# A change to a kernel

A Trainium2 kernel in raw Bass. Each change is traced through the code before it is run; then its result is given, and at the end why.

## The inputs

From the reference program:

~~~python
kernel_name = 'mk_xattn_ffn_d1_seqx_r4_8d5bec'
~~~

The reference program's inputs, by name, type and shape:

~~~text
x: float32 [64, 128, 256]
ctx_768: float32 [64, 128, 192]
L0_xattn_Wq: float32 [256, 1024]
L0_xattn_Wk: float32 [192, 1024]
L0_xattn_Wv: float32 [192, 1024]
L0_xattn_Wo: float32 [1024, 256]
L0_xattn_bo: float32 [256]
L0_xattn_q_down: float32 [256, 32]
L0_xattn_q_up: float32 [32, 1024]
L0_xattn_q_alpha: float32 [1]
L0_xattn_k_down: float32 [192, 32]
L0_xattn_k_up: float32 [32, 1024]
L0_xattn_k_alpha: float32 [1]
L0_xattn_v_down: float32 [192, 32]
L0_xattn_v_up: float32 [32, 1024]
L0_xattn_v_alpha: float32 [1]
L0_xattn_o_down: float32 [1024, 32]
L0_xattn_o_up: float32 [32, 256]
L0_xattn_o_alpha: float32 [1]
L0_xattn_Wk_ipa: float32 [192, 1024]
L0_xattn_Wv_ipa: float32 [192, 1024]
L0_ffn_w1: float32 [1024, 256]
L0_ffn_conv_w: float32 [1024, 1, 3]
L0_ffn_conv_b: float32 [1024]
L0_ffn_w2: float32 [256, 1024]
~~~

## The kernel

This version passes the check below. Parts that the changes do not touch are left out, as marked.

~~~python
from contextlib import ExitStack
import concourse.bass as bass
from concourse import mybir
F32 = mybir.dt.float32
F32R = mybir.dt.float32r
BF16 = mybir.dt.bfloat16
ALU = mybir.AluOpType
ACT = mybir.ActivationFunctionType
AX = mybir.AxisListType
P = 128
SEQS, TOK, DM = 64, 128, 256
CD = 192
CH = CD // 2
HEADS, DH = 16, 64
ID = HEADS * DH
RANK = 32
IPA = 4
ORG = TOK - IPA
HID = 1024
NB = 4
GROUPS = SEQS // NB
T = NB * TOK
PAIRS = HEADS // 2
QUADS = HEADS // 4
CHUNKS = QUADS * NB
HALVES = 2 * CHUNKS
CT = HID // P
LN_EPS = 1e-5
CLIP = 1e-5
MAGIC = 12582912.0
UNITS = 2 + 6 * QUADS
U_Q, U_K, U_V = (0, 3), (1, 4), (2, 5)
N_STATS, N_VAR, N_POW, N_NORM = 0, 5, 6, 7
N_XT = 8
N_CIN = 7
N_CSPLIT = 8
N_KI = 10
N_Q, N_K, N_V = (10, 14), (11, 15), (13, 16)
N_QUAD = (0, 8, 15, 23)
TERNARY = 5
TERNARY_SUM = TERNARY + 4
M_FIN = 2
M_SCALE = 1
EARLY_HALVES = N_XT + 2
M_X2 = (4, 7)
M_STATS = 7
M_POW, M_NORM = 9, 9
M_QT, M_BC1 = 13, 14
M_F1 = 15
M_TILE = (0, 1, 2, 4, 5, 6, 8, 9)
M_LAG = (1, 1, 2, 3, 3)
M_HOFF = 4
M_HMAX = M_F1 + M_TILE[-1] + M_HOFF
# ... lines 54 to 56 left out
M_COPY = M_Q2 + 2
L_X2, L_NORM, L_QT, L_F2 = (4, 5), 7, 13, M_HMAX + 8
Q2_PLACE = (0, 0, 1, 1)
FINISH_HALVES = M_F2[1] + M_FIN + 1
class At:
    def __init__(self, off, reg=None, lo=None, hi=None):
        self.off, self.reg = off, reg
        self.lo, self.hi = (off, off) if reg is None else (lo, hi)
    def shift(self, k):
        return At(self.off + k, self.reg, self.lo + k, self.hi + k)
    def exists(self, first=0):
        return self.lo >= first and self.hi < GROUPS
    def count(self, per, k):
        return per * self.off + k if self.reg is None else self.reg * per + (per * self.off + k)
def chunk_at(g, s):
    return (g.shift(-1), s + CHUNKS) if s < 0 else (g, s)
def quad_at(n):
    return N_QUAD.index(n) if n in N_QUAD else None
def is_last(g):
    return g.reg is None and g.off == GROUPS - 1
def is_drain(g):
    return g.reg is None and g.off == GROUPS
def tile_at(n):
    return M_TILE.index(n) if n in M_TILE else -1
def need(eng, sem, value):
    if isinstance(value, int) and value <= 0:
        return
    eng.wait_ge(sem, value)
def run_groups(eng, steps):
    for g in (0, 1):
        for n in range(HALVES):
            steps(At(g), n)
    with eng.Fori(2, GROUPS - 1) as reg:
        for n in range(HALVES):
            steps(At(0, reg, 2, GROUPS - 2), n)
    for g in (GROUPS - 1, GROUPS, GROUPS + 1):
        for n in range(HALVES):
            steps(At(g), n)
def program(nc, x, ctxT, cipaT, Wq, Wk, Wv, Wo, bo, q_downT, q_up, k_downT, k_up, v_downT, v_up, o_downT, o_up,
            alphas, Wk_ipa, Wv_ipa, w1T, conv_w, conv_b, w2T, out):
    with ExitStack() as ctx:
        def sb(name, shape, dt=F32):
            return ctx.enter_context(nc.sbuf_tensor(name, shape, dt))
        def sem(name):
            return ctx.enter_context(nc.semaphore(name))
        WQ = [sb(f"WQ{i}", [P, 2, ID], F32R) for i in "hl"]
        WK = [sb(f"WK{i}", [P, ID], F32R) for i in "hl"]
        WKR = [sb(f"WKR{i}", [P, ID], F32R) for i in "hl"]
        WV = [sb(f"WV{i}", [P, ID], F32R) for i in "hl"]
        WVR = [sb(f"WVR{i}", [P, ID], F32R) for i in "hl"]
        WO = [sb(f"WO{i}", [P, PAIRS, DM], F32R) for i in "hl"]
        W1 = sb("W1", [P, 2, HID], BF16)
        W2 = sb("W2", [P, CT, DM], BF16)
        BO = sb("BO", [P, DM])
        CW = sb("CW", [P, CT, 3])
        CB = sb("CB", [P, CT])
        WD = sb("WD", [P, 2])
        IDF = sb("IDF", [P, P])
        IDB = sb("IDB", [P, P], BF16)
        ONES = sb("ONES", [P, 1])
        HALF = sb("HALF", [P, NB])
        XIN = sb("XIN", [P, NB, DM])
        CRAW = sb("CRAW", [P, T])
        RRAW = sb("RRAW", [P, T])
        KI = RRAW[:, 0:PAIRS * NB * IPA].rearrange("p (k n) -> p k n", k=PAIRS)
        XT = [sb(f"XT{i}", [P, 2, T], F32R) for i in "hl"]
        CTH = [sb(f"CT{i}", [P, T], F32R) for i in "hl"]
        CTR = sb("CTR", [P, T], F32R)
        QM = sb("QM", [P, PAIRS, 2, T])
        KT = sb("KT", [P, PAIRS, NB, TOK])
        V = sb("V", [P, NB, ID])
        SM = [sb(f"SM{i}", [P, 4, TOK]) for i in range(2)]
        PT = sb("PT", [P, 4, TOK])
        OT = [[sb(f"OT{i}{c}", [P, 2, TOK], F32R) for c in range(2)] for i in "hl"]
        OF = sb("OF", [P, 2, TOK])
        MX = [sb(f"MX{i}", [P, 8]) for i in range(2)]
        SU = [sb(f"SU{i}", [P, 8]) for i in range(2)]
        RC = [sb(f"RC{i}", [P, 8]) for i in range(2)]
        XRES = sb("XRES", [P, NB, DM])
        X2 = sb("X2", [P, NB, DM])
        Q1T = sb("Q1T", [P, 2, T], BF16)
        BC = sb("BC", [P, T])
        GBS = sb("GBS", [P, 4, NB, TOK])
        GB = [GBS[:, i] for i in range(4)]
        HP = sb("HP", [P, CT // 2, T, 2])
        BS = [sb(f"BS{i}", [P, NB, 6]) for i in range(2)]
        MV = [sb(f"MV{i}", [P, NB, 2]) for i in range(2)]
        VE = [sb(f"VE{i}", [P, NB]) for i in range(2)]
        RS = [sb(f"RS{i}", [P, NB]) for i in range(2)]
        AM = [sb(f"AM{i}", [P, NB]) for i in range(2)]
        AR = [sb(f"AR{i}", [P, NB]) for i in range(2)]
        AS = [sb(f"AS{i}", [P, NB]) for i in range(2)]
        AD = [sb(f"AD{i}", [P, NB]) for i in range(2)]
        SMALL = sb("SMALL", [P, 8])
        IDLE = sb("IDLE", [P, 2 + QUADS])
        HT = [HP[:, j // 2, :, j % 2] for j in range(CT)]
        h_flat = HP[:].rearrange("p k t i -> p (k t i)")
        h_rows = h_flat.rearrange("p (j t) -> p j t", j=CT)
        gb_flat = GBS[:].rearrange("p i b t -> p (i b t)")
        XN2 = gb_flat[:, 2 * T:4 * T].rearrange("p (b d) -> p b d", d=DM)
        Q1 = gb_flat[:, T:2 * T].bitcast(BF16).rearrange("p (b d) -> p b d", d=DM)
        Q2 = [h_rows[:, j, 0:T // 2].bitcast(BF16) for j in range(CT)]
        OUTT = h_rows[:, 0:NB, T // 2:T]
        HM = GB[1]
        PS = ctx.enter_context(nc.psum_tensor("PS", [P, 8, 512], F32))
        psS = PS[:, 0, :].rearrange("p (h k) -> p h k", h=4)
        psT = PS[:, 1, :].rearrange("p (h k) -> p h k", h=4)
        psO = PS[:, 2, 0:2 * TOK].rearrange("p (a k) -> p a k", a=2)
        psY = [PS[:, 3 + i, :].rearrange("p (b d) -> p b d", b=2) for i in range(2)]
        psU = [PS[:, 5 + i, :] for i in range(2)]
        psF = PS[:, 7, :]
        F1_BANKS = [PS[:, i, :] for i in (5, 0, 1, 2, 7)]
        last_q1t, last_bc = PS[:, 6, :], PS[:, 3, :]
        last_f2 = [PS[:, c, :] for c in range(2)]
        last_xn2 = XIN
        last_q1 = CRAW[:].bitcast(BF16).rearrange("p (b d) -> p b d", d=DM)
        consts, ident = sem("consts"), sem("ident")
        small_in = [sem(f"small_in{i}") for i in range(3)]
        w_in = [sem(f"w_in{i}") for i in range(6)]
        du_full, du_used = sem("du_full"), sem("du_used")
        wsum, wsum_all, wscale = sem("wsum"), sem("wsum_all"), sem("wscale")
        w_high, w_low, wv_low = sem("w_high"), sem("w_low"), sem("wv_low")
        padded = sem("padded")
        wq_steps = sem("wq_steps")
        kv_full, kv_used, ipa_out = sem("kv_full"), sem("kv_used"), sem("ipa_out")
        zeroed = sem("zeroed")
        x_in, c_in = sem("x_in"), sem("c_in")
        ln1_stats, ln1_mv, ln1_var, ln1_rstd, ln1_done = (sem(n) for n in ("ln1_stats", "ln1_mv", "ln1_var", "ln1_rstd", "ln1_done"))
        unit_full = sem("unit_full")
        unit_free = [sem(f"unit_free{i}") for i in range(2)]
        xt_high = sem("xt_high")
        c_high = sem("c_high")
        c_split = sem("c_split")
        ki_in = sem("ki_in")
        kipa_in = sem("kipa_in")
        vipa_in = [sem(f"vipa_in{q}") for q in range(QUADS)]
        s_full, max_done, sub_done, exp_done, sum_done, rec_done, p_done = (
            sem(n) for n in ("s_full", "max_done", "sub_done", "exp_done", "sum_done", "rec_done", "p_done"))
        s_used = sem("s_used")
        t_full, pt_done, o_full, ot_high, ot_done, y_done = (
# ... lines 197 to 202 left out
        q1t_full, q1t_done, bc_full, bc_done = (sem(n) for n in ("q1t_full", "q1t_done", "bc_full", "bc_done"))
        f1_full, g_done, t1_done, t2_done, t3_done, th_done, h_done = (
            sem(n) for n in ("f1_full", "g_done", "t1_done", "t2_done", "t3_done", "th_done", "h_done"))
        hm_done, ht_full = sem("hm_done"), sem("ht_full")
        q2_scaled = sem("q2_scaled")
        q2_done = sem("q2_done")
        copy_done = sem("copy_done")
        f2_full, fin_done = sem("f2_full"), sem("fin_done")
        out_done = sem("out_done")
        vipa_dram = nc.dram_tensor("v_ipa_rows", [SEQS * IPA, ID], F32, kind="Internal").ap()
        kipa_dram = nc.dram_tensor("k_ipa_columns", [GROUPS, P, PAIRS * NB * IPA], F32, kind="Internal").ap()
# ... lines 214 to 237 left out
        DU_O = len(du)
        DU_N = DU_O + 4
# ... lines 240 to 244 left out
        LORA_O, FIRST_K, FIRST_V = N_V[1], N_K[0], N_V[0]
        block = ctx.enter_context(nc.Block())
        @block.sync
        def _(sp):
            def seqs(t, g):
                v = t.rearrange("(g b) t d -> g t b d", b=NB)
                return v[g.off if g.reg is None else g.reg + g.off]
            def project(g, n):
                if n == 0:
                    need(sp, unit_full, g.count(UNITS, 2 - UNITS))
                    sp.dma_start(XIN[:], seqs(x, g)).then_inc(x_in, 16)
                if n == N_CIN:
                    need(sp, kipa_in, g.count(QUADS, 0))
                    i = g.off if g.reg is None else g.reg + g.off
                    sp.dma_start(CRAW[:], ctxT[i][0:P, :]).then_inc(c_in, 16)
                    sp.dma_start(RRAW[0:64, :], ctxT[i][P:CD, :]).then_inc(c_in, 16)
                    sp.dma_start(RRAW[64:128, :], ctxT[i][P:CD, :]).then_inc(c_in, 16)
                if n == N_KI:
                    sp.wait_ge(c_split, g.count(1, 1))
                    i = g.off if g.reg is None else g.reg + g.off
                    sp.dma_start(RRAW[:, 0:PAIRS * NB * IPA], kipa_dram[i]).then_inc(ki_in, 16)
                q = quad_at(n - N_K[0])
                if q is not None:
                    need(sp, o_full, g.count(CHUNKS, 4 * q + NB - CHUNKS))
                    rows_of = vipa_dram.rearrange("(g b j) n -> g j b n", b=NB, j=IPA)
                    i = g.off if g.reg is None else g.reg + g.off
                    sp.dma_start(V[ORG:TOK, :, 256 * q:256 * q + 256],
                                 rows_of[i][:, :, 256 * q:256 * q + 256]).then_inc(vipa_in[q], 16)
            def attend(g, n):
                if n == 12 and g.exists():
                    need(sp, x2_done, g.count(2, 0))
                    sp.dma_start(XRES[:], seqs(x, g)).then_inc(xres_in, 16)
            def finish(g, n):
                if is_last(g) and n == FINISH_HALVES - 1:
                    for c in range(2):
                        sp.wait_ge(fin_done, g.count(2, c + 1))
                        sp.dma_start(seqs(out, g)[:, 2 * c:2 * c + 2, :], OUTT[:, 2 * c:2 * c + 2, :]).then_inc(out_done, 16)
                elif n == FINISH_HALVES - 1:
                    sp.wait_ge(fin_done, g.count(2, 2))
                    sp.dma_start(seqs(out, g), OUTT).then_inc(out_done, 16)
            def ipa_weights(t, tr, src, i):
                sp.dma_start(t[0:CH, :], src[0:CH, :]).then_inc(w_in[i], 16)
                sp.dma_start(tr[0:CH, :], src[CH:CD, :]).then_inc(w_in[i], 16)
# ... lines 288 to 298 left out
            sp.wait_ge(padded, 3)
            for t, src in ((SMALL[:, 0:4], alphas.broadcast_to([P, 4])), (q_dn_t[0:RANK, :], q_downT), (q_up_t[0:RANK, :], q_up)):
                sp.dma_start(t, src).then_inc(small_in[0], 16)
            for t, src in ((k_dn_t[0:RANK, 0:CD], k_downT), (v_dn_t[0:RANK, 0:CD], v_downT),
# ... lines 303 to 306 left out
            for t, src in ((o_dn_t[0:RANK, :], o_downT), (o_up_t[0:RANK, :], o_up),
                           (BO[:], bo.broadcast_to([P, DM])), (CW[:], conv_w), (CB[:], conv_b)):
                sp.dma_start(t, src).then_inc(small_in[2], 16)
            sp.wait_ge(kv_used, 12)
# ... lines 311 to 317 left out
            def steps(g, n):
                attend(g, n)
                if g.exists():
                    project(g, n + HALVES)
                if g.shift(1).exists(1):
                    project(g.shift(1), n)
                if g.shift(-2).exists():
                    finish(g.shift(-2), n + HALVES)
                if g.shift(-1).exists():
                    finish(g.shift(-1), n)
            run_groups(sp, steps)
            sp.wait_ge(out_done, 16 * (GROUPS + 1))
        @block.tensor
        def _(pe):
            mm = pe.matmul
            def unit(g, u):
                need(pe, unit_free[u % 2], g.count(UNITS // 2, u // 2))
                return psU[u % 2]
            def project(g, n):
                if n == N_XT:
                    pe.wait_ge(ln1_done, g.count(1, 1))
                    for k in range(2):
                        bank = unit(g, k)
                        for b in range(NB):
                            m = pe.transpose(bank[:, TOK * b:TOK * b + TOK], XIN[:, b, P * k:P * k + P], IDF[:])
                        m.then_inc(unit_full, 1)
                for a in range(2):
                    q = quad_at(n - N_Q[a])
                    if q is not None:
                        tile = 2 * q + a
                        if tile == 0:
                            pe.wait_ge(unit_free[1], g.count(UNITS // 2, 1))
                        bank = unit(g, 2 + 6 * q + U_Q[a])
                        parts = [(w, xt, k) for k in range(2) for w, xt in ((0, 0), (0, 1), (1, 0))]
                        for i, (w, xt, k) in enumerate(parts):
                            m = mm(bank, WQ[w][:, k, P * tile:P * tile + P], XT[xt][:, k, :], start=(i == 0), stop=(i == 5))
                        m.then_inc(unit_full, 1)
                    q = quad_at(n - N_K[a])
                    if q is not None:
                        tile = slice(P * (2 * q + a), P * (2 * q + a) + P)
                        pe.wait_ge(c_split, g.count(1, 1))
                        bank = unit(g, 2 + 6 * q + U_K[a])
                        parts = [(WK[0], CTH[0]), (WK[0], CTH[1]), (WK[1], CTH[0]), (WKR[0], CTR), (WKR[1], CTR)]
                        for i, (w, c) in enumerate(parts):
                            m = mm(bank, w[:, tile], c[:], start=(i == 0), stop=(i == 4))
                        m.then_inc(unit_full, 1)
                    q = quad_at(n - N_V[a])
                    if q is not None:
                        bank = unit(g, 2 + 6 * q + U_V[a])
                        cols = slice(256 * q, 256 * q + 256)
                        parts = [(CTH[0], WV[0]), (CTH[1], WV[0]), (CTH[0], WV[1]), (CTR, WVR[0]), (CTR, WVR[1])]
                        for b in range(2):
                            tok = slice(TOK * (2 * a + b), TOK * (2 * a + b) + TOK)
                            for i, (c, w) in enumerate(parts):
                                m = mm(bank[:, 256 * b:256 * b + 256], c[:, tok], w[:, cols], start=(i == 0), stop=(i == 4))
                        m.then_inc(unit_full, 1)
            def p_v(g, s):
                gc, c = chunk_at(g, s - 3)
                if gc.exists():
                    q, b = divmod(c, NB)
                    pe.wait_ge(pt_done, gc.count(CHUNKS, c + 1))
                    need(pe, ot_high, gc.count(CHUNKS, c))
                    if b == 0:
                        u = 2 + 6 * q
# ... lines 382 to 389 left out
            def transpose_p(g, s):
                gc, c = chunk_at(g, s - 2)
                if gc.exists():
                    pe.wait_ge(p_done, gc.count(CHUNKS, c + 1))
                    for h in range(4):
                        m = pe.transpose(psT[:, h, :], SM[c % 2][:, h, :], IDF[:])
                    m.then_inc(t_full, 1)
            def scores(g, s):
                if g.exists():
                    q, b = divmod(s, NB)
                    if b == 0:
                        u = 2 + 6 * q
                        pe.wait_ge(unit_free[0], g.count(UNITS // 2, (u + U_K[1]) // 2 + 1))
                        pe.wait_ge(unit_free[1], g.count(UNITS // 2, (u + U_Q[1]) // 2 + 1))
                        pe.wait_ge(kipa_in, g.count(QUADS, q + 1))
                    need(pe, s_used, g.count(CHUNKS, s))
                    for h in range(4):
# ... lines 407 to 422 left out
            def finish_last(g, n):
                if n == L_QT:
# ... lines 425 to 434 left out
                    m.then_inc(q1t_full, 1)
                j = tile_at(n - M_F1)
                if 0 <= j < CT:
                    if j == 0:
# ... lines 439 to 444 left out
                    if j >= len(F1_BANKS):
                        pe.wait_ge(g_done, g.count(CT, j + 1 - len(F1_BANKS)))
                    for k in range(2):
                        m = mm(F1_BANKS[j % len(F1_BANKS)], W1[:, k, P * j:P * j + P], Q1T[:, k, :], start=(k == 0), stop=(k == 1))
# ... lines 449 to 469 left out
            def finish(g, n):
# ... lines 471 to 473 left out
                if n == M_QT:
                    pe.wait_ge(q1_done, g.count(1, 1))
                    need(pe, fin_done, g.count(2, 0))
                    bank = psF.bitcast(BF16).rearrange("p (k b t) -> p k b t", k=2, b=NB)
                    for k in range(2):
# ... lines 479 to 481 left out
                if n == M_BC1:
# ... lines 483 to 486 left out
                    m.then_inc(bc_full, 1)
                j = tile_at(n - M_F1)
                if 0 <= j < CT:
                    if j == 0:
                        pe.wait_ge(bc_done, g.count(1, 1))
                    else:
                        pe.wait_ge(g_done, g.count(CT, j))
                    for k in range(2):
                        m = mm(psF, W1[:, k, P * j:P * j + P], Q1T[:, k, :], start=(k == 0), stop=(k == 1))
# ... lines 496 to 518 left out
            def lora_product(i):
                need(pe, du_used, i - 4)
                if i == 0:
                    pe.wait_ge(small_in[0], 3 * 16)
# ... lines 523 to 535 left out
            def ipa_product(i):
                need(pe, kv_used, i - 2)
                bank = PS[:, i % 3, :]
                if i < PAIRS:
                    mm(bank[:, 0:256], wki_raw[0:CH, P * i:P * i + P], ci_t[0:CH, :], start=True, stop=False)
                    mm(bank[:, 0:256], wkir_raw[0:CH, P * i:P * i + P], cir_t[0:CH, :], start=False, stop=True).then_inc(kv_full, 1)
                else:
                    a, c = divmod(i - PAIRS, 2)
                    mm(bank, ci_t[0:CH, P * a:P * a + P], wvi_raw[0:CH, 512 * c:512 * c + 512], start=True, stop=False)
                    mm(bank, cir_t[0:CH, P * a:P * a + P], wvir_raw[0:CH, 512 * c:512 * c + 512], start=False, stop=True).then_inc(kv_full, 1)
# ... lines 546 to 568 left out
            def ternary(g, n):
                if g.off == 0 and n == TERNARY_SUM:
                    pe.wait_ge(wsum, 2)
                    mm(psF[:, 0:2], ONES[:].broadcast_to([P, P]), SMALL[:, 4:6], start=True, stop=True).then_inc(wsum_all, 1)
                if g.off == 1 and n == 0:
                    pe.wait_ge(wscale, 4)
# ... lines 575 to 595 left out
        def _(act):
            def project(g, n):
                if n == N_CSPLIT:
                    act.wait_ge(c_in, g.count(48, 48))
                    need(act, unit_full, g.count(UNITS, 0))
                    act.activation(CTH[0][:], CRAW[:], ACT.Identity)
                    act.activation(CTR[:], RRAW[:], ACT.Identity).then_inc(c_high, 1)
                if n == N_XT:
                    for k in range(2):
                        act.wait_ge(unit_full, g.count(UNITS, k + 1))
                        act.activation(XT[0][:, k, :], psU[k], ACT.Identity).then_inc(xt_high, 1)
                for a in range(2):
                    q = quad_at(n - N_Q[a] - 1)
                    if q is not None:
                        u = 2 + 6 * q + U_Q[a]
                        act.wait_ge(unit_full, g.count(UNITS, u + 1))
                        act.activation(QM[0:64, 2 * q + a, 0, :], psU[u % 2][0:64, :], ACT.Identity)
                        act.activation(QM[64:128, 2 * q + a, 1, :], psU[u % 2][64:128, :], ACT.Identity).then_inc(unit_free[u % 2], 1)
                    q = quad_at(n - N_K[a] - 1)
                    if q is not None:
                        u = 2 + 6 * q + U_K[a]
                        act.wait_ge(unit_full, g.count(UNITS, u + 1))
                        act.activation(KT[:, 2 * q + a, :, 0:ORG], psU[u % 2].rearrange("p (b t) -> p b t", b=NB)[:, :, 0:ORG],
                                       ACT.Identity).then_inc(unit_free[u % 2], 1)
                q = quad_at(n - N_V[1] - 1)
                if q is not None:
                    u = 2 + 6 * q + U_V[1]
                    act.wait_ge(unit_full, g.count(UNITS, u + 1))
                    act.activation(V[0:ORG, 2:4, 256 * q:256 * q + 256],
                                   psU[u % 2][0:ORG, :].rearrange("p (b n) -> p b n", b=2), ACT.Identity).then_inc(unit_free[u % 2], 1)
            def transposed_copy(g, s):
                gc, c = chunk_at(g, s - 2)
                if gc.exists():
                    act.wait_ge(t_full, gc.count(CHUNKS, c + 1))
                    act.activation(PT[:], psT, ACT.Identity).then_inc(pt_done, 1)
            def output_copies(g, s):
                gc, c = chunk_at(g, s - 3)
                if gc.exists():
                    act.wait_ge(o_full, gc.count(CHUNKS, c + 1))
                    act.activation(OT[0][c % 2][:], psO, ACT.Identity)
                    need(act, ot_done, gc.count(CHUNKS, c))
                    act.activation(OF[:], psO, ACT.Identity).then_inc(ot_high, 1)
            def exponentials(g, s):
                if g.exists():
                    act.wait_ge(sub_done, g.count(CHUNKS, s + 1))
                    for h in range(4):
                        m = act.activation(SM[s % 2][:, h, 0:ORG], psS[:, h, 0:ORG], ACT.Exp, bias=MX[s % 2][:, h:h + 1],
                                           accum_out=SU[s % 2][:, h:h + 1])
                    m.then_inc(s_used, 1)
                    act.activation(SM[s % 2][:, :, ORG:TOK], SM[s % 2][:, :, ORG:TOK], ACT.Exp).then_inc(exp_done, 1)
            def finish(g, n):
                if n == L_QT and is_last(g):
                    act.wait_ge(bc_full, g.count(2, 1))
                    need(act, g_done, g.count(CT, 0))
                    act.activation(BC[:], last_bc, ACT.Identity).then_inc(bc_done, 1)
                if n == M_QT + 1:
                    act.wait_ge(q1t_full, g.count(1, 1))
                    bank = last_q1t if is_last(g) else psF
                    act.activation(Q1T[:].rearrange("p k t -> p (k t)"), bank.bitcast(BF16), ACT.Identity).then_inc(q1t_done, 1)
                if n == M_COPY:
                    act.wait_ge(q2_done, g.count(CT, NB))
                    act.activation(OUTT, X2[:], ACT.Identity).then_inc(copy_done, 1)
                if n == M_BC1 + 1 and not is_last(g):
                    act.wait_ge(bc_full, g.count(2, 1))
                    need(act, g_done, g.count(CT, 0))
                    act.activation(BC[:], psF, ACT.Identity).then_inc(bc_done, 1)
                j = tile_at(n - M_F1 - M_LAG[0])
                if 0 <= j < CT:
                    act.wait_ge(g_done, g.count(CT, j + 1))
                    if j < NB:
                        need(act, out_done, g.count(16, 0))
                    act.activation(HT[j].rearrange("p (b t) -> p b t", b=NB), GB[j % 4], ACT.Identity,
                                   bias=CB[:, j:j + 1], scale=CW[:, j, 1:2]).then_inc(t1_done, 1)
                j = tile_at(n - M_F1 - M_LAG[3])
                if 0 <= j < CT:
                    act.wait_ge(t3_done, g.count(CT, j + 1))
                    act.activation(GB[j % 4], HT[j].rearrange("p (b t) -> p b t", b=NB), ACT.Tanh,
                                   scale=0.5).then_inc(th_done, 1)
            def high_part(i):
                raw, high, _, factor = splits[i]
                act.wait_ge(du_used, du_of_split[i])
                act.activation(high, raw, ACT.Identity, scale=factor).then_inc(w_high, 1)
            def ipa_copy(i):
                act.wait_ge(kv_full, i + 1)
                bank = PS[:, i % 3, :]
                if i < PAIRS:
                    act.activation(ki_all[:, :, i, :], bank[:, 0:256].rearrange("p (g n) -> p g n", g=GROUPS), ACT.Identity).then_inc(kv_used, 1)
                else:
                    a, c = divmod(i - PAIRS, 2)
                    act.activation(vi_t[:, a, 512 * c:512 * c + 512], bank, ACT.Identity).then_inc(kv_used, 1)
            for n in range(N_XT):
                project(At(0), n)
            for i in range(PAIRS):
                ipa_copy(i)
            for n in range(N_XT, EARLY_HALVES):
                project(At(0), n)
            for i in range(PAIRS, 12):
                ipa_copy(i)
            for i in range(6):
                high_part(i)
            act.wait_ge(w_low, 4)
            act.wait_ge(wv_low, 2)
            for n in range(EARLY_HALVES, HALVES):
                project(At(0), n)
                if n == LORA_O + 1:
                    high_part(6)
                    high_part(7)
            act.wait_ge(small_in[2], 5 * 16)
            def steps(g, n):
                if is_drain(g) and n == 3:
                    output_copies(g, 2)
                if n % 2 == 0:
                    if not (is_drain(g) and n == 4):
                        output_copies(g, n // 2)
                    transposed_copy(g, n // 2)
                if g.exists():
                    project(g, n + HALVES)
                if g.shift(1).exists(1):
# ... lines 714 to 722 left out
        def _(dve):
            dve.memset(ONES[:], 1.0)
            dve.memset(HALF[:], -0.5).then_inc(consts, 1)
            def variance(g, i, stats_sem, mv_sem, var_sem):
                dve.wait_ge(stats_sem, g.count(1, 1))
                dve.memset(IDLE[:, i:i + 1], 0.0)
                for b in range(NB):
                    m = dve.bn_aggr(MV[i][:, b, :], BS[i][:, b, :])
                m.then_inc(mv_sem, 1)
                dve.wait_ge(mv_sem, g.count(1, 1))
                dve.tensor_scalar(VE[i][:], MV[i][:, :, 1], LN_EPS, None, ALU.add).then_inc(var_sem, 1)
            def normalise(i, dst, src):
                for b in range(NB):
                    m = dve.tensor_scalar(dst[:, b, :], src[:, b, :], MV[i][:, b, 0:1], RS[i][:, b:b + 1],
                                          ALU.subtract, ALU.mult)
                return m
            def scales(g, i, clip, levels, worth):
                step = lambda k: dve.wait_ge(quant[i], g.count(3, k))
                step(1)
                dve.tensor_scalar(AM[i][:], AR[i][:], clip, None, ALU.max).then_inc(quant[i], 1)
                step(2)
                dve.tensor_scalar(AD[i][:], AM[i][:], worth, WD[:, i:i + 1], ALU.mult, ALU.mult)
                dve.reciprocal(AR[i][:], AM[i][:]).then_inc(quant[i], 1)
                step(3)
                dve.tensor_scalar(AS[i][:], AR[i][:], levels, None, ALU.mult).then_inc(scale_done, 1)
            def project(g, n):
                if n in (N_STATS, N_STATS + 1):
                    if n == N_STATS:
                        dve.wait_ge(x_in, g.count(16, 16))
                    for b in range(2 * (n - N_STATS), 2 * (n - N_STATS) + 2):
                        m = dve.bn_stats(BS[0][:, b, :], XIN[:, b, :])
                    if n == N_STATS + 1:
                        m.then_inc(ln1_stats, 1)
                if n == N_VAR:
                    variance(g, 0, ln1_stats, ln1_mv, ln1_var)
                if n == N_NORM:
                    dve.wait_ge(ln1_rstd, g.count(1, 1))
                    normalise(0, XIN, XIN).then_inc(ln1_done, 1)
                if n == N_CSPLIT:
                    dve.wait_ge(c_high, g.count(1, 1))
                    dve.tensor_tensor(CTH[1][:], CRAW[:], CTH[0][:].bitcast(F32), ALU.subtract)
                    dve.tensor_tensor(CTR[64:128, :], RRAW[64:128, :], CTR[64:128, :].bitcast(F32), ALU.subtract).then_inc(c_split, 1)
                if n == N_XT + 1:
                    for k in range(2):
                        dve.wait_ge(xt_high, g.count(2, k + 1))
                        dve.tensor_tensor(XT[1][:, k, :], psU[k], XT[0][:, k, :].bitcast(F32), ALU.subtract).then_inc(unit_free[k], 1)
            def value_copy(g, n):
                q = quad_at(n - N_V[0] - 1)
                if q is not None:
                    u = 2 + 6 * q + U_V[0]
                    dve.wait_ge(unit_full, g.count(UNITS, u + 1))
                    dve.tensor_copy(V[0:ORG, 0:2, 256 * q:256 * q + 256],
                                    psU[u % 2][0:ORG, :].rearrange("p (b n) -> p b n", b=2)).then_inc(unit_free[u % 2], 1)
            def attend_sums(g, s):
                gc, c = chunk_at(g, s - 1)
                if gc.exists():
                    dve.wait_ge(exp_done, gc.count(CHUNKS, c + 1))
                    dve.tensor_reduce(SU[c % 2][:, 4:8], SM[c % 2][:, :, ORG:TOK], AX.X, ALU.add).then_inc(sum_done, 1)
                    dve.wait_ge(sum_done, gc.count(CHUNKS, c + 1))
                    dve.reciprocal(RC[c % 2][:], SU[c % 2][:]).then_inc(rec_done, 1)
            def attend_maxima(g, s):
                if g.exists():
                    dve.wait_ge(s_full, g.count(CHUNKS, s + 1))
                    dve.tensor_reduce(MX[s % 2][:, 4:8], psS[:, :, ORG:TOK], AX.X, ALU.max, negate=True).then_inc(max_done, 1)
                    dve.tensor_reduce(MX[s % 2][:, 0:4], psS[:, :, 0:ORG], AX.X, ALU.max, negate=True)
                    dve.wait_ge(max_done, g.count(CHUNKS, s + 1))
                    dve.tensor_tensor(SM[s % 2][:, :, ORG:TOK], psS[:, :, ORG:TOK],
                                      MX[s % 2][:, 4:8].unsqueeze(2).broadcast_to([P, 4, IPA]), ALU.add).then_inc(sub_done, 1)
            def finish_last(g, n):
                for c in range(2):
                    if n == L_X2[c]:
                        dve.wait_ge(y_done, g.count(CHUNKS, CHUNKS - 2 + 2 * c))
                        dve.wait_ge(xres_done, g.count(NB, 2 * c + 2))
                        if c == 0:
                            dve.wait_ge(copy_done, g.count(1, 0))
                        dve.tensor_tensor(X2[:, 2 * c:2 * c + 2, :], psY[c], XRES[:, 2 * c:2 * c + 2, :], ALU.add).then_inc(x2_done, 1)
                if n == L_X2[1]:
                    dve.wait_ge(x2_done, g.count(2, 2))
# ... lines 801 to 804 left out
                if n == L_NORM:
# ... lines 806 to 811 left out
                    for b in range(NB):
                        m = dve.tensor_scalar(last_xn2[:, b, :], last_xn2[:, b, :], AS[0][:, b:b + 1], MAGIC, ALU.mult, ALU.add)
                    m.then_inc(q1_scaled, 1)
                    dve.wait_ge(q1_scaled, g.count(1, 1))
                    dve.tensor_scalar(last_q1, last_xn2[:], MAGIC, None, ALU.subtract).then_inc(q1_done, 1)
                j = tile_at(n - M_F1)
                if 0 <= j < CT:
                    dve.wait_ge(f1_full, g.count(CT, j + 1))
                    if j == 0:
                        dve.wait_ge(bc_done, g.count(1, 1))
                    if j >= 4:
                        dve.wait_ge(h_done, g.count(CT, j - 3))
                    dve.tensor_tensor(GB[j % 4].rearrange("p b t -> p (b t)"), F1_BANKS[j % len(F1_BANKS)], BC[:],
                                      ALU.mult).then_inc(g_done, 1)
                j = tile_at(n - M_F1 - M_LAG[2])
                if 0 <= j < CT:
                    conv_next(g, j)
                j = tile_at(n - M_F1 - M_LAG[1])
                if 0 <= j < CT:
                    conv_before(g, j)
                j = tile_at(n - M_F1 - M_LAG[4])
                if 0 <= j < CT:
                    gate(g, j)
# ... lines 835 to 842 left out
                if n == M_Q2:
                    dve.wait_ge(bc_full, g.count(2, 2))
                    for k in range(CT // 2 + 1):
                        if k < CT // 2:
                            for j in range(2 * k, 2 * k + 2):
                                if j >= 4:
                                    dve.wait_ge(q2_done, g.count(CT, j - 3))
                                dve.tensor_tensor(GB[j % 4].rearrange("p b t -> p (b t)"), HT[j], last_bc, ALU.mult).then_inc(q2_scaled, 1)
                        if k > 0:
                            dve.wait_ge(q2_scaled, g.count(CT, 2 * k))
                            for j in range(2 * k - 2, 2 * k):
                                dve.tensor_scalar(Q2[j], GB[j % 4].rearrange("p b t -> p (b t)"), MAGIC, MAGIC,
                                                  ALU.add, ALU.subtract).then_inc(q2_done, 1)
                if n == L_F2:
                    for c in range(2):
# ... lines 858 to 860 left out
                        for b in range(2 * c, 2 * c + 2):
                            m = dve.scalar_tensor_tensor(out=OUTT[:, b, :], in0=last_f2[c][:, DM * (b % 2):DM * (b % 2) + DM],
                                                         scalar=AD[1][:, b:b + 1], in1=OUTT[:, b, :], op0=ALU.mult, op1=ALU.add)
                        m.then_inc(fin_done, 1)
            def conv_next(g, j):
                dve.wait_ge(t2_done, g.count(CT, j + 1))
                y = HT[j].rearrange("p (b t) -> p b t", b=NB)
                dve.scalar_tensor_tensor(out=y[:, :, 0:TOK - 1], in0=GB[j % 4][:, :, 1:TOK], scalar=CW[:, j, 2:3],
                                          in1=y[:, :, 0:TOK - 1], op0=ALU.mult, op1=ALU.add).then_inc(t3_done, 1)
            def conv_before(g, j):
                dve.wait_ge(t1_done, g.count(CT, j + 1))
                y = HT[j].rearrange("p (b t) -> p b t", b=NB)
                dve.scalar_tensor_tensor(out=y[:, :, 1:TOK], in0=GB[j % 4][:, :, 0:TOK - 1], scalar=CW[:, j, 0:1],
                                         in1=y[:, :, 1:TOK], op0=ALU.mult, op1=ALU.add).then_inc(t2_done, 1)
            def gate(g, j):
                dve.wait_ge(th_done, g.count(CT, j + 1))
                y = HT[j].rearrange("p (b t) -> p b t", b=NB)
                dve.scalar_tensor_tensor(out=y, in0=GB[j % 4], scalar=1.0, in1=y, op0=ALU.add, op1=ALU.mult).then_inc(h_done, 1)
            def channel_max(b):
                dve.tensor_reduce(HM[:, b, :], HP[:, :, TOK * b:TOK * b + TOK, :].rearrange("p k t i -> p t k i"), AX.XY, ALU.max,
                                  apply_absolute_value=True).then_inc(hm_done, 1)
            def finish(g, n):
# ... lines 883 to 885 left out
                for c in range(2):
                    if n == M_F2[c] + M_FIN:
# ... lines 888 to 890 left out
                        for b in range(2 * c, 2 * c + 2):
                            m = dve.scalar_tensor_tensor(out=OUTT[:, b, :], in0=psF[:, DM * (b % 2):DM * (b % 2) + DM],
                                                         scalar=AD[1][:, b:b + 1], in1=OUTT[:, b, :], op0=ALU.mult, op1=ALU.add)
                        m.then_inc(fin_done, 1)
                for c in range(2):
                    if n == M_X2[c]:
                        dve.wait_ge(y_done, g.count(CHUNKS, CHUNKS - 2 + 2 * c))
                        dve.wait_ge(xres_done, g.count(NB, 2 * c + 2))
                        if c == 0:
                            need(dve, copy_done, g.count(1, 0))
                        dve.tensor_tensor(X2[:, 2 * c:2 * c + 2, :], psY[c], XRES[:, 2 * c:2 * c + 2, :], ALU.add).then_inc(x2_done, 1)
                if n == M_STATS:
                    dve.wait_ge(x2_done, g.count(2, 2))
# ... lines 904 to 912 left out
                if n == M_NORM + M_SCALE:
                    need(dve, h_done, g.count(CT, 0))
                    scales(g, 0, CLIP, 127.0, 1.0 / 127.0)
                    dve.wait_ge(scale_done, g.count(2, 1))
                    for b in range(NB):
                        m = dve.tensor_scalar(XN2[:, b, :], XN2[:, b, :], AS[0][:, b:b + 1], MAGIC, ALU.mult, ALU.add)
                    m.then_inc(q1_scaled, 1)
                    dve.wait_ge(q1_scaled, g.count(1, 1))
                    dve.tensor_scalar(Q1, XN2, MAGIC, None, ALU.subtract).then_inc(q1_done, 1)
                j = tile_at(n - M_F1)
                if 0 <= j < CT:
                    dve.wait_ge(f1_full, g.count(CT, j + 1))
                    if j == 0:
                        dve.wait_ge(bc_done, g.count(1, 1))
                    if j >= 4:
                        dve.wait_ge(h_done, g.count(CT, j - 3))
                    dve.tensor_tensor(GB[j % 4].rearrange("p b t -> p (b t)"), psF, BC[:], ALU.mult).then_inc(g_done, 1)
                j = tile_at(n - M_F1 - M_LAG[2])
                if 0 <= j < CT:
                    conv_next(g, j)
                j = tile_at(n - M_F1 - M_LAG[1])
                if 0 <= j < CT:
                    conv_before(g, j)
                j = tile_at(n - M_F1 - M_LAG[4])
                if 0 <= j < CT:
                    gate(g, j)
# ... lines 939 to 948 left out
                for j in (2 * k + i for k in pairs for i in range(2)):
                    dve.wait_ge(bc_full, g.count(2, 2))
                    if j >= 4:
                        dve.wait_ge(q2_done, g.count(CT, j - 3))
                    dve.tensor_tensor(GB[j % 4].rearrange("p b t -> p (b t)"), HT[j], psF, ALU.mult).then_inc(q2_scaled, 1)
                for k in pairs:
                    dve.wait_ge(q2_scaled, g.count(CT, 2 * k + 2))
                    for j in range(2 * k, 2 * k + 2):
                        dve.tensor_scalar(Q2[j], GB[j % 4].rearrange("p b t -> p (b t)"), MAGIC, MAGIC,
                                          ALU.add, ALU.subtract).then_inc(q2_done, 1)
            for n in range(EARLY_HALVES):
                project(At(0), n)
            dve.wait_ge(small_in[0], 3 * 16)
            dve.tensor_scalar(SMALL[:, 0:4], SMALL[:, 0:4], 1.0 / RANK, None, ALU.mult).then_inc(wq_steps, 1)
            dve.wait_ge(wq_steps, 1)
            dve.wait_ge(w_in[0], 16)
            def low_part(i):
                raw, high, lo_, factor = splits[i]
                dve.wait_ge(w_high, i + 1)
                dve.scalar_tensor_tensor(out=lo_, in0=raw, scalar=factor, in1=high.bitcast(F32),
                                         op0=ALU.mult, op1=ALU.subtract).then_inc(w_low, 1)
            def merge(i):
                dve.wait_ge(du_full, i + 1)
                bank = PS[:, i % 5, :]
                if i < DU_O:
                    raw, k = du[i][4], du[i][5]
                else:
                    a = 2 * (i - DU_O)
                    raw, k, bank = wo_raw[:, a:a + 2, :], 3, bank.rearrange("p (a n) -> p a n", a=2)
                dve.scalar_tensor_tensor(out=raw, in0=bank, scalar=SMALL[:, k:k + 1], in1=raw,
                                         op0=ALU.mult, op1=ALU.add).then_inc(du_used, 1)
            for i in range(DU_O):
                if i == 4:
# ... lines 982 to 999 left out
            def ternary_abs(i):
                dve.wait_ge(w_in[3], 32)
                dve.tensor_reduce(SMALL[:, 4 + i:5 + i], raws[i][0], AX.X, ALU.add, apply_absolute_value=True).then_inc(wsum, 1)
            def ternary_scale():
                dve.wait_ge(wsum_all, 1)
                dve.tensor_scalar(WD[:], psF[:, 0:2], 1.0 / (HID * DM), CLIP, ALU.mult, ALU.max).then_inc(wscale, 1)
                dve.wait_ge(wscale, 1)
                dve.reciprocal(SMALL[:, 6:8], WD[:]).then_inc(wscale, 1)
            def ternary_round(i):
                dve.wait_ge(wscale, 2)
                dve.tensor_scalar(raws[i][0], raws[i][0], SMALL[:, 6 + i:7 + i], MAGIC, ALU.mult, ALU.add).then_inc(wq_steps, 1)
            def ternary_min(i):
                dve.wait_ge(wq_steps, 2 + i)
                dve.tensor_scalar(raws[i][0], raws[i][0], MAGIC, 1.0, ALU.subtract, ALU.min).then_inc(wq_steps, 1)
            def ternary_max(i):
                dve.wait_ge(wq_steps, 4 + i)
                dve.tensor_scalar(raws[i][1][:].rearrange("p a n -> p (a n)"), raws[i][0], -1.0, None, ALU.max).then_inc(wscale, 1)
            def ternary(n):
                step = (n - TERNARY) // 2 if n >= TERNARY and (n - TERNARY) % 2 == 0 else None
                if step in (0, 1):
                    ternary_abs(step)
                if step == 3:
                    ternary_scale()
                if step in (4, 5):
                    ternary_round(step - 4)
                if step in (6, 7):
                    ternary_min(step - 6)
                if step in (8, 9):
                    ternary_max(step - 8)
            def steps(g, n):
                if n % 2 == 0:
                    attend_sums(g, n // 2)
                if g.exists():
                    value_copy(g, n + HALVES)
                if g.shift(1).exists(1):
                    value_copy(g.shift(1), n)
                if n % 2 == 0:
                    attend_maxima(g, n // 2)
                if g.reg is None and g.off == 0:
                    ternary(n)
                if g.shift(-2).exists():
                    finish(g.shift(-2), n + HALVES)
                if g.exists():
                    project(g, n + HALVES)
                if g.shift(1).exists(1):
                    project(g.shift(1), n)
                if g.shift(-1).exists():
                    finish(g.shift(-1), n)
            run_groups(dve, steps)
        @block.gpsimd
        def _(pool):
            pool.memset(IDF[:], 0.0).then_inc(ident, 1)
            pool.wait_ge(ident, 1)
            pool.affine_select(out=IDF[:], in_=IDF[:], compare_op=ALU.not_equal, fill=1.0, base=0,
                               pattern=[[-1, P]], channel_multiplier=1).then_inc(ident, 1)
            pool.wait_ge(ident, 2)
            pool.tensor_copy(IDB[:], IDF[:]).then_inc(ident, 1)
            pool.memset(x2_flat, 0.0).then_inc(padded, 1)
            pool.memset(qm_flat[:, 6144:8192], 0.0).then_inc(padded, 1)
            pool.memset(kt_flat[:, 2048:4096], 0.0).then_inc(padded, 1)
            pool.wait_ge(consts, 1)
            def carrier(g, i):
                if g.reg is not None:
                    pool.tensor_tensor(IDLE[:, 2 + i:3 + i], HALF[:, 0:1], HALF[:, 0:1], ALU.add)
            def project(g, n):
                if n == N_POW:
                    pool.wait_ge(ln1_var, g.count(1, 1))
                    pool.tensor_tensor(RS[0][:], VE[0][:], HALF[:], ALU.pow).then_inc(ln1_rstd, 1)
                q = quad_at(n - N_V[0])
                if q is not None:
                    pool.wait_ge(ki_in, g.count(16, 16))
                    need(pool, s_full, g.count(CHUNKS, 4 * q + NB - CHUNKS))
                    carrier(g, q)
                    for a in range(2 * q, 2 * q + 2):
                        m = pool.tensor_copy(KT[:, a, :, ORG:TOK], KI[:, a, :].rearrange("p (b j) -> p b j", b=NB))
                    m.then_inc(kipa_in, 1)
            def attend(g, n):
                s, half = divmod(n, 2)
                gc, c = chunk_at(g, s - 1)
                if half == 0 and gc.exists():
                    pool.wait_ge(rec_done, gc.count(CHUNKS, c + 1))
                    for i, part in enumerate((SM[c % 2][:, :, 0:ORG], SM[c % 2][:, :, ORG:TOK])):
                        shape = [P, 4, (ORG, IPA)[i]]
                        m = pool.tensor_tensor(part, part, RC[c % 2][:, 4 * i:4 * i + 4].unsqueeze(2).broadcast_to(shape), ALU.mult)
                    m.then_inc(p_done, 1)
            def finish(g, n):
                if n == M_POW:
                    pool.wait_ge(ln2_var, g.count(1, 1))
                    pool.tensor_tensor(RS[1][:], VE[1][:], HALF[:], ALU.pow).then_inc(ln2_rstd, 1)
            for n in range(EARLY_HALVES):
                project(At(0), n)
            for i in (3, 5):
                raw, high, lo_, _ = splits[i]
                pool.wait_ge(w_high, i + 1)
                pool.tensor_tensor(lo_, raw, high.bitcast(F32), ALU.subtract).then_inc(wv_low, 1)
            pool.wait_ge(w_low, 4)
            pool.wait_ge(wv_low, 2)
            pool.wait_ge(du_used, DU_O)
            pool.memset(QM[0:64, :, 1, :], 0.0).then_inc(zeroed, 1)
            pool.wait_ge(zeroed, 1)
            pool.memset(QM[64:128, :, 0, :], 0.0).then_inc(zeroed, 1)
            pool.wait_ge(zeroed, 2)
            pool.wait_ge(du_used, DU_N)
            for n in range(EARLY_HALVES, HALVES):
                project(At(0), n)
            def attend_low(g, n):
                s, half = divmod(n, 2)
                gc, c = chunk_at(g, s - 3)
                if half == 1 and gc.exists():
                    pool.wait_ge(ot_high, gc.count(CHUNKS, c + 1))
                    pool.tensor_tensor(OT[1][c % 2][:], OF[:], OT[0][c % 2][:].bitcast(F32),
                                       ALU.subtract).then_inc(ot_done, 1)
            def residual(g, n):
                if n in (16, 18, 20, 22) and g.exists():
                    b = (n - 16) // 2
                    pool.wait_ge(xres_in, g.count(16, 16))
                    pool.tensor_tensor(XRES[:, b, :], XRES[:, b, :], BO[:], ALU.add).then_inc(xres_done, 1)
            def steps(g, n):
                if g.exists():
                    project(g, n + HALVES)
                if g.shift(-2).exists():
                    finish(g.shift(-2), n + HALVES)
                if g.shift(1).exists(1):
                    project(g.shift(1), n)
                if g.shift(-1).exists():
                    finish(g.shift(-1), n)
                residual(g, n)
                attend(g, n)
                attend_low(g, n)
            run_groups(pool, steps)
def kernel(**inputs):
    import numpy as np
    import concourse.bacc as bacc
    from concourse.bass_utils import run_bass_kernel_spmd
    a = {k: np.asarray(v) for k, v in inputs.items()}
# ... lines 1135 to 1149 left out
    for name, v in arrays.items():
        v = np.ascontiguousarray(v)
        feeds[f"in_{name}"] = v
        args.append(nc.dram_tensor(f"in_{name}", v.shape, mybir.dt.from_np(v.dtype), kind="ExternalInput").ap())
    args.append(nc.dram_tensor("out_y", (SEQS, TOK, DM), F32, kind="ExternalOutput").ap())
# ... lines 1155 to 1158 left out
~~~

## The check

Each version is built for the chip and then run in the instruction-level simulator with its race detector on. The run must end, and the outputs must be finite and agree with the reference within bounds. A version can fail by a data race, a semaphore race, a deadlock, NaN or inf, wrong values, a read of memory that it has not written, or a refusal by the build. The simulator fills memory that was never written with NaN and refuses most reads of bytes that still belong to an earlier tile.

## Change 1, to the kernel above

~~~diff
--- before.py
+++ after.py
@@ -148,7 +148,7 @@
         AS = [sb(f"AS{i}", [P, NB]) for i in range(2)]
         AD = [sb(f"AD{i}", [P, NB]) for i in range(2)]
         SMALL = sb("SMALL", [P, 8])
-        IDLE = sb("IDLE", [P, 2 + QUADS])
+        IDLE = sb("IDLE", [P, 2 + QUADS + CT])
         HT = [HP[:, j // 2, :, j % 2] for j in range(CT)]
         h_flat = HP[:].rearrange("p k t i -> p (k t i)")
         h_rows = h_flat.rearrange("p (j t) -> p j t", j=CT)
@@ -659,13 +659,6 @@
                     act.wait_ge(bc_full, g.count(2, 1))
                     need(act, g_done, g.count(CT, 0))
                     act.activation(BC[:], psF, ACT.Identity).then_inc(bc_done, 1)
-                j = tile_at(n - M_F1 - M_LAG[0])
-                if 0 <= j < CT:
-                    act.wait_ge(g_done, g.count(CT, j + 1))
-                    if j < NB:
-                        need(act, out_done, g.count(16, 0))
-                    act.activation(HT[j].rearrange("p (b t) -> p b t", b=NB), GB[j % 4], ACT.Identity,
-                                   bias=CB[:, j:j + 1], scale=CW[:, j, 1:2]).then_inc(t1_done, 1)
                 j = tile_at(n - M_F1 - M_LAG[3])
                 if 0 <= j < CT:
                     act.wait_ge(t3_done, g.count(CT, j + 1))
@@ -1086,6 +1079,14 @@
                 if n == M_POW:
                     pool.wait_ge(ln2_var, g.count(1, 1))
                     pool.tensor_tensor(RS[1][:], VE[1][:], HALF[:], ALU.pow).then_inc(ln2_rstd, 1)
+                j = tile_at(n - M_F1 - M_LAG[0])
+                if 0 <= j < CT:
+                    pool.wait_ge(g_done, g.count(CT, j + 1))
+                    if j < NB:
+                        need(pool, out_done, g.count(16, 0))
+                    carrier(g, QUADS + j)
+                    pool.tensor_scalar(HT[j].rearrange("p (b t) -> p b t", b=NB), GB[j % 4], CW[:, j, 1:2], CB[:, j:j + 1],
+                                       ALU.mult, ALU.add).then_inc(t1_done, 1)
             for n in range(EARLY_HALVES):
                 project(At(0), n)
             for i in (3, 5):
~~~

### Trace

1. Hunks.
 - `IDLE` grows from `[P, 6]` to `[P, 14]` fp32.
 - ScalarE's `finish` loses the tap `HT[j] = GB[j % 4]*CW[:, j, 1:2] + CB`, its waits on `g_done` and `out_done`, and its `t1_done` increment.
 - GpSimd's `finish` gains the same tap as `tensor_scalar`, the same two waits, `carrier(g, QUADS + j)` and the `t1_done` increment.

2. Does the wider `IDLE` fit? The limit is 224 − 16 = 208 KiB, or 212,992 bytes per partition. The printed tensors, in bytes:
 - WQ to WO 65,536; W1 and W2 8,192; BO 1,024; XIN, CRAW and RRAW 8,192; XT, CTH and CTR 14,336.
 - QM, KT and V 65,536; SM, PT, OT and OF 11,264; XRES and X2 8,192; Q1T and BC 4,096; GBS 8,192; HP 16,384. Subtotal 210,944.
 - IDF, IDB, CW, CB, WD, ONES and HALF 924; the statistics tensors and SMALL 672; old IDLE 24.

 This gives 212,564 before and 212,596 after. If each tensor were padded to 32 bytes, the new total would be 212,864. The space fits, narrowly.

3. Carrier indices: `IDLE[:, 2 + i:3 + i]` with i = 4..11 reaches columns 6..13, inside 14. VectorE's memsets use columns 0 and 1; the old carriers use 2..5. `HALF` is ready through `pool.wait_ge(consts, 1)`. Nothing reads the column.

4. Operands: `HT[j]` has step 2 and splits to [P,4,128]; `GB[j % 4]` is [P,4,128]; the scalars are [P,1] fp32. All are in SBUF, so the PSUM ban on GpSimd is untouched. ALU mult then add matches scale and bias, apart from rounding.

5. Who orders the `CW` and `CB` loads before GpSimd reads them? ScalarE had `act.wait_ge(small_in[2], 5 * 16)`; GpSimd prints no such wait. It does print `pool.wait_ge(du_used, DU_N)` before its groups. Those merges follow `du_full`, and the last four products use `o_dn_t` and `o_up_t`, loaded under `small_in[2]` with CW and CB. The body of `lora_product` is partly unseen. However, `residual` on this queue already reads `BO`, a member of the same five-load batch, with this cover and no `small_in[2]` wait of its own. The Trainium skill's DMA page says partial counts prove no landing, so that cover must be the full 80.

6. `GB` hazards. Tile 0: VectorE writes GB[0] at n=15 and raises `g_done` to 8g+1; GpSimd waits for that at n=16. Tile 4 (n=20) reuses GB[0] after `h_done` 8g+1. ScalarE's tanh overwrite waits `t3_done`, which follows t2, which follows `t1_done`. The last tile is n=25 on GpSimd and waits 8g+8. Each read is bracketed.

7. `HT` write-after-read. `OUTT` occupies flat rows 0..3, exactly tiles 0..3; `if j < NB: need(pool, out_done, g.count(16, 0))` came along. For group 2 that is 32, the two earlier stores; group 2's own store needs its later `fin_done`, so it cannot supply the count. ScalarE's old tanh reads reach VectorE by `th_done`, and its `OUTT` copy by `copy_done`; both precede the new `g_done`. PE's readers of Q2 finish ahead of VectorE's final adds, whose waits are partly left out.

8. What did ScalarE lose? Its next `OUTT` copy once followed its own `out_done` wait. Now the chain is pool `out_done`, `t1_done`, VectorE's work, `q2_done`, then `act.wait_ge(q2_done, g.count(CT, NB))`. Its tanh still has `t3_done`.

9. Can GpSimd's blocking close a cycle? At half 16 it waits for tile 0 from VectorE's half 15 before it does its own `residual` and `attend`. VectorE's half 15 needs `f1_full`, `bc_done` and chunks already fed by GpSimd's earlier halves. PE's `transpose_p` uses chunk s−2, whose `p_done` came two halves earlier. At half 16 VectorE's `conv_before` wants t1 of tile 0; GpSimd reaches it needing nothing later from VectorE. At n=21 its `project` first waits `s_full` for 8 chunks, scored by about half 14. The store needed at half 16 is of group g−2, whose SP issue precedes that half unless unseen `M_F2` is much larger than its neighbours suggest. PE's `steps` is unseen; the printed lags show no cycle.

10. Loop ends: `finish(g.shift(-1), n)` covers group 0 at step 1 and group 15 at the first drain step; `finish_last` uses the same `M_F1` slots, so 128 increments match 128 waits. `t1_done` keeps one producer engine. In the register loop the two waits precede an instruction, the carrier, as in `project`.

11. The riskiest new access is the `CW`/`CB` read, closed by `pool.wait_ge(du_used, DU_N)`. The `HT` overwrite is closed by `g_done` and `out_done`. No fault is found; a pass is expected, with residual risk in the tight space and the unseen PE order.

Verdict before the run: it passes the check (chance of passing: 85 in 100).

### Result

The version was refused by the build.

~~~text
AssertionError: ran out of SBUF while allocating tensor IDLE (dt.float32[128, 14]); need 56B, have 32B (base=229312, top=229344)
  line 1156, in kernel: program(nc, *args)
  line 151, in program: IDLE = sb("IDLE", [P, 2 + QUADS + CT])
  line 99, in sb: return ctx.enter_context(nc.sbuf_tensor(name, shape, dt))
~~~

## Trying a fix

The message says that `IDLE` with shape `[128, 14]` needs 56 bytes per partition while 32 remain between base 229312 and top 229344. The change set this off by widening `[P, 2 + QUADS]`, 6 columns or 24 bytes, by `CT` = 8 columns; step 2 of the trace accepted that total. A repair must keep the array within 8 fp32 columns and still order every carrier rewrite. Columns 0 and 1 belong to VectorE and 2 to 5 to the old carriers, so tiles can alternate over 6 and 7. Reuse after two tiles is ordered: VectorE runs `conv_before` of tile j, which waits for its `t1_done`, before the multiplication that raises `g_done` for tile j + 2. One shared column would lack this order, since tile j + 1's multiplication can precede it.

~~~diff
--- before.py
+++ after.py
@@ -149,5 +149,5 @@
         AD = [sb(f"AD{i}", [P, NB]) for i in range(2)]
         SMALL = sb("SMALL", [P, 8])
-        IDLE = sb("IDLE", [P, 2 + QUADS + CT])
+        IDLE = sb("IDLE", [P, 4 + QUADS])
         HT = [HP[:, j // 2, :, j % 2] for j in range(CT)]
         h_flat = HP[:].rearrange("p k t i -> p (k t i)")
@@ -1085,5 +1085,5 @@
                     if j < NB:
                         need(pool, out_done, g.count(16, 0))
-                    carrier(g, QUADS + j)
+                    carrier(g, QUADS + j % 2)
                     pool.tensor_scalar(HT[j].rearrange("p (b t) -> p b t", b=NB), GB[j % 4], CW[:, j, 1:2], CB[:, j:j + 1],
                                        ALU.mult, ALU.add).then_inc(t1_done, 1)
~~~

Eight fp32 columns take 32 bytes, exactly the space reported, and the highest carrier column is 7. The wait for `g_done` of tile j + 2 follows `t1_done` of tile j, so the rewrite is ordered. No printed SBUF tensor follows `IDLE`. The remaining risk is a second fault hidden by the build refusal: the moved tap's cover for `CW` and `CB`, or a cycle through left-out lines. A pass remains likely. Chance of passing: 77 in 100.

The patched version passed the check.

The pass confirms that `[P, 4 + QUADS]` fits and that alternating the carriers over two columns satisfies the race detector; the patched version was not run on a chip. No run tested the two hunks separately. The patch cures the fault: the moved tap and its carriers stay, and only the separate column for each tile is given up. The sentence before the patch, "A repair must keep the array within 8 fp32 columns", is too strong: carriers could also write other storage. Their reuse of columns 2 to 5 was not tested.

## Why change 1 failed

The deciding rule comes from the message: the whole request must fit between the allocator's base and top. Before the change the request was 6 × 4 = 24 bytes per partition, and that small size alone protected the line. The figure of about 208 KiB usable on the Trainium skill's SBUF page is approximate and does not replace what the builder reports as left.

On a chip. The build refuses this version, so no program exists and nothing reaches a chip.

The trace in hindsight. Step 2 went wrong: "The space fits, narrowly." Its sums recount correctly: 212,540 bytes before `IDLE`, 212,596 with it, and 212,864 with rounding to 32 bytes. The false part is the limit. It assumed that all 212,992 bytes left by 224 KiB less 16 KiB belong to the tensors named in `program`. If the scratch lies below the tensors and each tensor is rounded to 32 bytes, the message shows 160 bytes that the sum did not hold: 128 already used beyond the rounded total and 32 withheld at the top. Neither the message nor the printed lines explain those bytes.

The printed shapes showed a margin of just 128 bytes after rounding, against a growth of 32 bytes, raw or rounded, in a tensor used only as a write target. That should have left a refusal open as a serious outcome; step 11 named tight space as residual risk yet the verdict still gave 85.

The trace named no second fault. The moved tap, its waits and its `t1_done` increment stay in the patched version, which agrees with steps 4 to 10 as far as the simulator goes.

To carry over. When a change enlarges an SBUF tensor in a kernel whose rounded total comes within a few hundred bytes of 208 KiB, treat the builder's own reservations as able to use up that margin. A growth of 32 bytes can then decide the build.
